# A change to a kernel

A Trainium2 kernel in Tile for eight cores. Each change is traced through the code before it is run; then its result is given, and at the end why.

## The inputs

From the reference program:

~~~python
kernel_name = 'mk_xattn_seq_d1_seqx_r4_c0a098'
~~~

The reference program's inputs, by name, type and shape, before any split over the cores:

~~~text
x: bfloat16 [2, 1024, 256]
ctx_768: bfloat16 [2, 154, 192]
L0_xattn_ln1_g: bfloat16 [256]
L0_xattn_ln1_b: bfloat16 [256]
L0_xattn_ln2_g: bfloat16 [256]
L0_xattn_ln2_b: bfloat16 [256]
L0_xattn_ln3_g: bfloat16 [256]
L0_xattn_ln3_b: bfloat16 [256]
L0_xattn_sa_wq: bfloat16 [256, 1024]
L0_xattn_sa_wk: bfloat16 [256, 1024]
L0_xattn_sa_wv: bfloat16 [256, 1024]
L0_xattn_sa_wo: bfloat16 [1024, 256]
L0_xattn_sa_bo: bfloat16 [256]
L0_xattn_ca_wq: bfloat16 [256, 1024]
L0_xattn_ca_wk: bfloat16 [192, 1024]
L0_xattn_ca_wv: bfloat16 [192, 1024]
L0_xattn_ca_wo: bfloat16 [1024, 256]
L0_xattn_ca_bo: bfloat16 [256]
L0_xattn_ff_w1: bfloat16 [256, 2048]
L0_xattn_ff_b1: bfloat16 [2048]
L0_xattn_ff_w2: bfloat16 [1024, 256]
L0_xattn_ff_b2: bfloat16 [256]
~~~

## The kernel

This version passes the check below.

~~~python
import contextlib
import functools
import concourse.bass as bass
from concourse import masks, mybir
from concourse.kernels.custom_comms.operand import DstId, remote_transfer
from concourse.libnrt import (
    TRN2_NUM_CORES_PER_NODE,
    PhysicalAddress,
    get_dma_mask_from_physical,
    logical_to_physical_core_id,
)
BF = mybir.dt.bfloat16
F32 = mybir.dt.float32
ACT = mybir.ActivationFunctionType
ALU = mybir.AluOpType
NODE = TRN2_NUM_CORES_PER_NODE
CHIP = [list(range(8))]
EPS = 1e-5
NH = 16
VW = 65
KW = 512
CW = KW + 2 * 4 * VW
def input_shard_spec():
    return {
        "x": ("core_a", ("core_b", "hbm"), None),
        "ctx_768": ("core_a", None, None),
    }
@functools.cache
def phys_table(node):
    return tuple(logical_to_physical_core_id(lg, node, trn_type="TRN2") for lg in range(NODE))
@functools.cache
def routes(node, lg, targets):
    ps = phys_table(node)
    per = min(16, min(bin(get_dma_mask_from_physical(ps[lg], ps[t])).count("1") for t in targets)) // len(targets)
    taken, out = 0, []
    for t in targets:
        free = get_dma_mask_from_physical(ps[lg], ps[t]) & ~taken
        mine = [e for e in range(16) if free >> e & 1][:per]
        assert len(mine) == per
        m = sum(1 << e for e in mine)
        taken |= m
        out.append((t, m))
    return tuple(out)
def arms_n():
    return NODE if phys_table(0) == phys_table(1) else 4 * NODE
def send_to(node, lg, targets, sem, src, dst_of):
    ps = phys_table(node)
    res = []
    for t, m in routes(node, lg, targets):
        pa = PhysicalAddress.from_phys(ps[t])
        res.append(
            remote_transfer(
                dst_ids=[DstId(rid=pa.rid, pnc=pa.pnc)],
                dma_engine_mask=m,
                remote_sem=sem,
                src=src,
                dst=dst_of(t),
            )
        )
    return res
def kernel(tc, ins, outs):
    nc = tc.nc
    I = {k.replace("L0_xattn_", ""): v for k, v in ins.items()}
    out = outs[0]
    SYNC = mybir.DependencyInfo(mybir.DependencyClass.Sync, mybir.DependencyReason.DATA)
    ENG = mybir.EngineType
    with (
        tc.sbuf_pool(name="const", bufs=1) as cp,
        tc.sbuf_pool(name="work", bufs=3) as wp,
        tc.psum_pool(name="psc", bufs=2) as pss,
        tc.psum_pool(name="psa", bufs=2) as psa,
        tc.psum_pool(name="psm", bufs=2) as psm,
        contextlib.ExitStack() as stack,
    ):
        x_sb = cp.tile([128, 2, 256], BF, name="x_sb")
        nc.sync.dma_start(out=x_sb[:], in_=I["x"].rearrange("o (t p) d -> p (o t) d", p=128))
        vec1 = cp.tile([4, 128], BF, name="vec1")
        for i, n in enumerate(("ln1_g", "ln1_b")):
            nc.scalar.dma_start(out=vec1[2 * i : 2 * i + 2, :], in_=I[n].rearrange("(a b) -> a b", b=128))
        wqkv = cp.tile([128, 3, 2, 1024], BF, name="wqkv")
        WQ = ("sa_wk", "sa_wq", "sa_wv")
        for lo, hi in ((0, 256), (256, 1024)):
            for j, n in enumerate(WQ):
                nc.sync.dma_start(out=wqkv[:, j, :, lo:hi], in_=I[n].rearrange("(k p) n -> p k n", p=128)[:, :, lo:hi])
        ctx_sb = cp.tile([77, 2, 192], BF, name="ctx_sb")
        cwk = cp.tile([96, 2, 1024], BF, name="cwk")
        cwv = cp.tile([96, 2, 1024], BF, name="cwv")
        vec2 = cp.tile([24, 128], BF, name="vec2")
        bo = cp.tile([128, 3, 256], BF, name="bo")
        wo = cp.tile([128, 8, 256], BF, name="wo")
        cwq = cp.tile([128, 2, 1024], BF, name="cwq")
        cwo = cp.tile([128, 8, 256], BF, name="cwo")
        w1 = cp.tile([128, 2, 2048], BF, name="w1")
        w2 = cp.tile([128, 8, 256], BF, name="w2")
        def late_loads(after):
            dmas = [
                (ctx_sb[:], I["ctx_768"].rearrange("o (t p) d -> p (o t) d", p=77)),
                (cwk[:], I["ca_wk"].rearrange("(k p) n -> p k n", p=96)),
                (cwv[:], I["ca_wv"].rearrange("(k p) n -> p k n", p=96)),
            ]
            for i, n in enumerate(("ln2_g", "ln2_b", "ln3_g", "ln3_b")):
                dmas.append((vec2[2 * i : 2 * i + 2, :], I[n].rearrange("(a b) -> a b", b=128)))
            dmas.append((vec2[8:24, :], I["ff_b1"].rearrange("(a b) -> a b", b=128)))
            for j, n in enumerate(("sa_bo", "ca_bo", "ff_b2")):
                dmas.append((bo[:, j], I[n][:].unsqueeze(0).to_broadcast([128, 256])))
            dmas += [
                (wo[:], I["sa_wo"].rearrange("(k p) n -> p k n", p=128)),
                (cwq[:], I["ca_wq"].rearrange("(k p) n -> p k n", p=128)),
                (cwo[:], I["ca_wo"].rearrange("(k p) n -> p k n", p=128)),
                (w1[:], I["ff_w1"].rearrange("(k p) n -> p k n", p=128)),
                (w2[:], I["ff_w2"].rearrange("(k p) n -> p k n", p=128)),
            ]
            for o, i in dmas:
                d = nc.sync.dma_start(out=o, in_=i)
                tc.add_manual_dep(d.ins, after.ins.name, SYNC, reason="after the exchange starts")
        warm = cp.tile([128, 512], BF, name="warm")
        nc.vector.memset(warm[:], 0.0)
        ident = cp.tile([128, 128], BF, name="ident")
        masks.make_identity(nc, ident[:])
        neghalf = cp.tile([128, 1], F32, name="neghalf")
        nc.gpsimd.memset(neghalf[:], -0.5)
        nc.scalar.preload_act_table(ACT.Exp)
        def ps1(shape, dt=F32):
            return psm.tile(shape, dt, tag="m", name="m")
        def pacc():
            return psa.tile([128, 512], F32, tag="acc", name="acc")
        def psc():
            return pss.tile([128, 2, 512], F32, tag="sc", name="sc")
        vec1T = cp.tile([128, 4], F32, name="vec1T")
        vec2T = cp.tile([128, 24], F32, name="vec2T")
        def ln_stats(src, name):
            st = wp.tile([128, 6], F32, tag="st", name="st")
            nc.vector.bn_stats(out=st[:], in_=src)
            mv = wp.tile([128, 2], F32, tag="mv", name="mv")
            nc.vector.bn_aggr(out=mv[:], in_=st[:])
            ve = wp.tile([128, 1], F32, tag="ve", name="ve")
            nc.vector.tensor_scalar(out=ve[:], in0=mv[:, 1:2], scalar1=EPS, scalar2=None, op0=ALU.add)
            rs = wp.tile([128, 1], F32, tag="rs", name="rs")
            nc.gpsimd.tensor_tensor(out=rs[:], in0=ve[:], in1=neghalf[:], op=ALU.pow)
            xh = wp.tile([128, 256], BF, tag="xh", name="xh")
            nc.vector.tensor_scalar(
                out=xh[:], in0=src, scalar1=mv[:, 0:1], scalar2=rs[:], op0=ALU.subtract, op1=ALU.mult
            )
            return xh
        def ln_T(xh, g, b, hT, col, act=False):
            tp = ps1([128, 2, 128], BF)
            for k in range(2):
                nc.tensor.transpose(tp[:, k], xh[:, k * 128 : k * 128 + 128], ident[:])
            for k in range(2):
                o = hT[:, k, col : col + 128]
                if act:
                    nc.scalar.activation(out=o, in_=tp[:, k], func=ACT.Identity, scale=g[:, k : k + 1], bias=b[:, k : k + 1])
                else:
                    nc.vector.tensor_scalar(out=o, in0=tp[:, k], scalar1=g[:, k : k + 1], scalar2=b[:, k : k + 1],
                                            op0=ALU.mult, op1=ALU.add)
        qT = [cp.tile([128, 2, 256], BF, name=f"qT{c}") for c in range(4)]
        kv = [cp.tile([128, CW], BF, name=f"kv{c}") for c in range(4)]
        kvr = [cp.tile([128, 3, CW], BF, name=f"kvr{c}") for c in range(4)]
        gath = [cp.tile([128, 7, 256], BF, name=f"gath{t}") for t in range(2)]
        hT = cp.tile([128, 2, 256], BF, name="hT")
        def kv_views(ap):
            kt = ap[:, 0:KW].rearrange("p (r n) -> p r n", r=2)
            va = ap[:, KW:CW].rearrange("p (t h e) -> p t h e", t=2, h=4)
            return kt, va
        for c in range(4):
            nc.gpsimd.memset(kv_views(kv[c])[1][:, :, :, 64:65], 1.0)
        v2 = cp.tile([77, 2, NH, VW], BF, name="v2")
        nc.gpsimd.memset(v2[:, :, :, 64:65], 1.0)
        def proj_k(c, j=0, dst=None, eng=None):
            kp = ps1([128, 2, 256]) if j == 0 else pacc()[:].rearrange("p (r n) -> p r n", r=2)
            for r in range(2):
                for k in range(2):
                    lo = c * 256 + r * 128
                    nc.tensor.matmul(kp[:, r], lhsT=wqkv[:, j, k, lo : lo + 128], rhs=hT[:, k],
                                     start=(k == 0), stop=(k == 1))
            if j == 0:
                nc.vector.tensor_copy(out=kv_views(kv[c])[0], in_=kp[:])
            elif c == 0:
                nc.scalar.copy(out=qT[c][:], in_=kp[:])
            else:
                nc.vector.tensor_copy(out=qT[c][:], in_=kp[:])
        def proj_v(c):
            va = kv_views(kv[c])[1]
            vp = ps1([128, 2, 256])
            for t in range(2):
                for k in range(2):
                    nc.tensor.matmul(vp[:, t], lhsT=hT[:, k, t * 128 : t * 128 + 128],
                                     rhs=wqkv[:, 2, k, c * 256 : c * 256 + 256], start=(k == 0), stop=(k == 1))
            src = vp[:].rearrange("p t (h e) -> p t h e", h=4)
            if c == 0:
                return nc.vector.tensor_copy(out=va[:, :, :, 0:64], in_=src)
            return nc.scalar.copy(out=va[:, :, :, 0:64], in_=src)
        ctxT = cp.tile([96, 2, 154], BF, name="ctxT")
        k2T = cp.tile([128, 8, 154], BF, name="k2T")
        def f_vec2():
            vps = ps1([128, 24], BF)
            nc.tensor.transpose(vps[:], vec2[:], ident[0:24, 0:24])
            nc.vector.tensor_copy(out=vec2T[:], in_=vps[:])
        def f_ctxT():
            cps = ps1([96, 2, 2, 78], BF)
            for k in range(2):
                for t in range(2):
                    nc.tensor.transpose(cps[:, k, t, 0:77], ctx_sb[:, t, k * 96 : k * 96 + 96], ident[0:77, 0:77])
            nc.vector.tensor_copy(out=ctxT[:].rearrange("p k (t n) -> p k t n", t=2), in_=cps[:, :, :, 0:77])
        def f_k2(j0, n):
            kp = ps1([128, 3, 154])
            for j in range(n):
                for k in range(2):
                    nc.tensor.matmul(kp[:, j], lhsT=cwk[:, k, (j0 + j) * 128 : (j0 + j) * 128 + 128],
                                     rhs=ctxT[:, k], start=(k == 0), stop=(k == 1))
            nc.vector.tensor_copy(out=k2T[:, j0 : j0 + n], in_=kp[:, 0:n])
        def f_v2(t, h):
            vp = ps1([77, 512])
            for k in range(2):
                nc.tensor.matmul(vp[:], lhsT=ctxT[:, k, t * 77 : t * 77 + 77], rhs=cwv[:, k, h * 512 : h * 512 + 512],
                                 start=(k == 0), stop=(k == 1))
            nc.vector.tensor_copy(out=v2[:, t, h * 8 : h * 8 + 8, 0:64],
                                  in_=vp[:].rearrange("p (h e) -> p h e", e=64))
        class Chunk:
            def __init__(self, qsel, ksel, vsel, part, oT, c):
                self.q, self.k, self.v, self.part, self.oT, self.c = qsel, ksel, vsel, part, oT, c
                self.acc = None
                self.pts = {}
            def qk(self, u, items):
                n = len(items)
                part = self.part
                sc = psc()
                for s, (r, kt) in enumerate(items):
                    for hh in range(2):
                        lo = hh * 64
                        nc.tensor.matmul(sc[0:part, hh, s * 128 : s * 128 + 128],
                                         lhsT=self.k(r, kt)[lo : lo + 64], rhs=self.q(r)[lo : lo + 64],
                                         start=True, stop=True)
                pt = wp.tile([128, 2, 512], BF, tag="pt", name="pt", bufs=12)
                nc.scalar.activation(out=pt[0:part], in_=sc[0:part], func=ACT.Exp, scale=0.125)
                self.pts[u] = (pt, items)
            def pv(self, u, last=False):
                first = self.acc is None
                if first:
                    self.acc = pacc()
                pt, items = self.pts.pop(u)
                for s, (r, kt) in enumerate(items):
                    for hh in range(2):
                        idx = r * 2 + hh
                        nc.tensor.matmul(self.acc[:, idx * VW : idx * VW + VW],
                                         lhsT=pt[0 : self.part, hh, s * 128 : s * 128 + 128], rhs=self.v(r, kt, hh),
                                         start=first, stop=last and s >= len(items) - 2, skip_group_check=True)
                        first = False
            def norm(self):
                a = self.acc[:, 0 : 4 * VW].rearrange("p (h e) -> p h e", e=VW)
                rr = wp.tile([128, 4], F32, tag="r", name="r")
                nc.vector.reciprocal(out=rr[:], in_=a[:, :, 64])
                self.o = wp.tile([128, 256], BF, tag="o", name="o")
                nc.vector.tensor_tensor(
                    out=self.o[:].rearrange("p (h e) -> p h e", e=64), in0=a[:, :, 0:64],
                    in1=rr[:].unsqueeze(2).to_broadcast([128, 4, 64]), op=ALU.mult,
                )
            def trans(self):
                tp = ps1([128, 2, 128], BF)
                for j in range(2):
                    nc.tensor.transpose(tp[:, j], self.o[:, j * 128 : j * 128 + 128], ident[:])
                nc.vector.tensor_copy(out=self.oT[:, 2 * self.c : 2 * self.c + 2], in_=tp[:])
        def self_chunk(t, c, oT):
            def src(kt):
                return kv_views(kv[c][:] if kt < 2 else kvr[c][:, kt // 2 - 1])
            return Chunk(
                lambda r: qT[c][:, r, t * 128 : t * 128 + 128],
                lambda r, kt: src(kt)[0][:, r, (kt % 2) * 128 : (kt % 2) * 128 + 128],
                lambda r, kt, hh: src(kt)[1][:, kt % 2, r * 2 + hh],
                128, oT, c,
            )
        def cross_chunk(c, q2T, oT):
            return Chunk(
                lambda r: q2T[:, 2 * c + r],
                lambda r, kt: k2T[:, 2 * c + r, kt * 77 : kt * 77 + 77],
                lambda r, kt, hh: v2[:, kt, 4 * c + 2 * r + hh],
                77, oT, c,
            )
        def out_proj(oT, w, res, dst):
            ps = ps1([128, 256])
            for j in range(8):
                nc.tensor.matmul(ps[:], lhsT=oT[:, j], rhs=w[:, j], start=(j == 0), stop=(j == 7))
            nc.vector.tensor_tensor(out=dst, in0=ps[:], in1=res, op=ALU.add)
        def T(shape, dt, name):
            return [cp.tile(shape, dt, name=f"{name}{t}") for t in range(2)]
        xb, x1, x1b, x2, x2b = (T([128, 256], F32, n) for n in ("xb", "x1", "x1b", "x2", "x2b"))
        oT, oT2, q2T, fT = (T([128, 8, 128], BF, n) for n in ("oT", "oT2", "q2T", "fT"))
        h2T, h3T = (T([128, 2, 128], BF, n) for n in ("h2T", "h3T"))
        y = T([128, 256], BF, "y")
        ge = [cp.tile([128, 8, 128], F32, name=f"ge{t}") for t in range(2)]
        def p_out1(t):
            nc.gpsimd.tensor_tensor(out=xb[t][:], in0=x_sb[:, t], in1=bo[:, 0], op=ALU.add)
            out_proj(oT[t], wo, xb[t][:], x1[t][:])
        xh2, xh3 = {}, {}
        def p_ln2a(t):
            xh2[t] = ln_stats(x1[t][:], "2")
            nc.gpsimd.tensor_tensor(out=x1b[t][:], in0=x1[t][:], in1=bo[:, 1], op=ALU.add)
        def p_ln2b(t):
            ln_T(xh2[t], vec2T[:, 0:2], vec2T[:, 2:4], h2T[t], 0)
        def p_q2(t, g):
            qp = ps1([128, 4, 128])
            for j in range(4):
                for k in range(2):
                    nc.tensor.matmul(qp[:, j], lhsT=cwq[:, k, (4 * g + j) * 128 : (4 * g + j) * 128 + 128],
                                     rhs=h2T[t][:, k], start=(k == 0), stop=(k == 1))
            nc.vector.tensor_copy(out=q2T[t][:, 4 * g : 4 * g + 4], in_=qp[:])
        def p_out2(t):
            out_proj(oT2[t], cwo, x1b[t][:], x2[t][:])
        def p_ln3a(t):
            xh3[t] = ln_stats(x2[t][:], "3")
            nc.gpsimd.tensor_tensor(out=x2b[t][:], in0=x2[t][:], in1=bo[:, 2], op=ALU.add)
        def p_ln3b(t):
            ln_T(xh3[t], vec2T[:, 4:6], vec2T[:, 6:8], h3T[t], 0)
        fps = {}
        def p_ff1(t, g):
            ps = psc()
            for half, off in ((0, 1024), (1, 0)):
                for j in range(4):
                    m = off + (4 * g + j) * 128
                    for k in range(2):
                        nc.tensor.matmul(ps[:, half, j * 128 : j * 128 + 128], lhsT=w1[:, k, m : m + 128],
                                         rhs=h3T[t][:, k], start=(k == 0), stop=(k == 1))
            fps[t, g] = ps
        def p_gelu(t, g):
            ps = fps[t, g]
            for j in range(4):
                m = 4 * g + j
                nc.scalar.activation(out=ge[t][:, m], in_=ps[:, 0, j * 128 : j * 128 + 128], func=ACT.Gelu,
                                     bias=vec2T[:, 16 + m : 17 + m])
                nc.vector.scalar_tensor_tensor(out=fT[t][:, m], in0=ps[:, 1, j * 128 : j * 128 + 128],
                                               scalar=vec2T[:, 8 + m : 9 + m], in1=ge[t][:, m],
                                               op0=ALU.add, op1=ALU.mult)
        def p_ff2(t):
            ps = ps1([128, 256])
            for m in range(8):
                nc.tensor.matmul(ps[:], lhsT=fT[t][:, m], rhs=w2[:, m], start=(m == 0), stop=(m == 7))
            nc.vector.tensor_tensor(out=y[t][:], in0=ps[:], in1=x2b[t][:], op=ALU.add)
        LOC = [(r, kt) for kt in range(2) for r in range(2)]
        REM = [[(r, kt) for kt in (2 * i, 2 * i + 1) for r in range(2)] for i in (1, 2, 3)]
        S = {(t, c): self_chunk(t, c, oT[t]) for t in range(2) for c in range(4)}
        X = {(t, c): cross_chunk(c, q2T[t], oT2[t]) for t in range(2) for c in range(4)}
        for t in range(2):
            nc.gpsimd.memset(gath[t][:], 0.0)
        cc = stack.enter_context(
            tc.collective(replica_groups=CHIP, shared_outs=[k[:] for k in kvr + gath], sems=6)
        )
        order = tc.manual_schedule(engines={ENG.PE, ENG.Activation})
        with order:
            wps = psc()
            for i in range(9):
                nc.tensor.matmul(wps[:, 0], lhsT=warm[:, 0:128], rhs=warm[:], start=True, stop=True)
            vps = ps1([128, 4], BF)
            nc.tensor.transpose(vps[:], vec1[:], ident[0:4, 0:4])
            nc.vector.tensor_copy(out=vec1T[:], in_=vps[:])
            xh = [ln_stats(x_sb[:, t], "1") for t in range(2)]
            ln_T(xh[0], vec1T[:, 0:2], vec1T[:, 2:4], hT, 0)
            ln_T(xh[1], vec1T[:, 0:2], vec1T[:, 2:4], hT, 128, act=True)
            gate = None
            pend = []
            for c in range(4):
                for part in range(3):
                    if part == 0:
                        proj_k(c)
                    elif part == 1:
                        proj_k(c, 1)
                    else:
                        g = proj_v(c)
                        if c == 2:
                            gate = g
                        pend += [(0, c), (1, c)]
                    if part != 1 and (c or part == 2) and part != 2 and pend:
                        k = pend.pop(0)
                        S[k].qk(0, LOC)
                    elif part == 2 and c and pend:
                        k = pend.pop(0)
                        S[k].qk(0, LOC)
            for k in pend:
                S[k].qk(0, LOC)
        late_loads(gate)
        for arm in tc.SwitchCoreId([ENG.Pool], n=arms_n()):
            lg, node = arm.logical, arm.node_id_4 & 1
            base = lg - lg % 4
            targets = tuple(base + (lg + d) % 4 for d in (1, 2, 3))
            for c in range(4):
                cc.remote_dma_fused(
                    send_to(node, lg, targets, cc.sems[c].sem, kv[c][:], lambda t: kvr[c][:, (lg - t - 1) % 4])
                )
        for c in range(4):
            cc.wait_inc(cc.sems[c], 15, acquire=[kvr[c][:]])
        fill0 = [f_ctxT, f_vec2] + [lambda j=j, n=n: f_k2(j, n) for j, n in ((0, 3), (3, 3), (6, 2))]
        fill0 += [lambda t=t, h=h: f_v2(t, h) for t in range(2) for h in range(2)]
        fill1 = [lambda: p_out1(0), lambda: p_ln2a(0), None, None, lambda: p_ln2b(0), lambda: p_q2(0, 0), lambda: p_q2(0, 1)]
        fills = {(0, 1, 1): fill0, (1, 1, 1): fill1}
        with tc.manual_schedule(engines={ENG.PE, ENG.Activation}):
            units = [(t, c, u) for t in range(2) for c in range(4) for u in (1, 2, 3)]
            queue = []
            trans = []
            def finish_unit(i):
                t, c, u = units[i]
                ch = S[t, c]
                if u == 1:
                    ch.pv(0)
                ch.pv(u, last=(u == 3))
                if u == 3:
                    ch.norm()
                    trans.append((i + 1, ch))
                while trans and trans[0][0] <= i:
                    trans.pop(0)[1].trans()
            for i, (t, c, u) in enumerate(units):
                S[t, c].qk(u, REM[u - 1])
                queue += fills.pop((t, c, u), [])
                if i >= 2:
                    finish_unit(i - 2)
                if queue:
                    f = queue.pop(0)
                    if f:
                        f()
            for f in queue:
                if f:
                    f()
            X[0, 0].qk(0, LOC)
            finish_unit(len(units) - 2)
            X[0, 1].qk(0, LOC)
            finish_unit(len(units) - 1)
            def cross_done(t, c):
                X[t, c].pv(0, last=True)
                X[t, c].norm()
            cross_done(0, 0)
            X[0, 2].qk(0, LOC)
            for _, ch in trans:
                ch.trans()
            p_out1(1)
            p_ln2a(1)
            cross_done(0, 1)
            X[0, 3].qk(0, LOC)
            X[0, 0].trans()
            cross_done(0, 2)
            X[0, 1].trans()
            cross_done(0, 3)
            X[0, 2].trans()
            p_ln2b(1)
            p_q2(1, 0)
            p_q2(1, 1)
            X[0, 3].trans()
            X[1, 0].qk(0, LOC)
            X[1, 1].qk(0, LOC)
            p_out2(0)
            p_ln3a(0)
            cross_done(1, 0)
            X[1, 2].qk(0, LOC)
            cross_done(1, 1)
            X[1, 3].qk(0, LOC)
            X[1, 0].trans()
            p_ln3b(0)
            cross_done(1, 2)
            X[1, 1].trans()
            cross_done(1, 3)
            p_ff1(0, 0)
            p_gelu(0, 0)
            X[1, 2].trans()
            p_ff1(0, 1)
            p_gelu(0, 1)
            X[1, 3].trans()
            p_out2(1)
            p_ln3a(1)
            p_ff2(0)
            p_ln3b(1)
            for g in range(2):
                p_ff1(1, g)
                p_gelu(1, g)
            p_ff2(1)
        def gather(t):
            for arm in tc.SwitchCoreId([ENG.Pool], n=arms_n()):
                lg, node = arm.logical, arm.node_id_4 & 1
                r, root = lg % 8, lg - lg % 8
                if r:
                    for tt in t:
                        cc.remote_dma_fused(
                            send_to(node, lg, (root,), cc.sems[4 + tt].sem, y[tt][:], lambda _: gath[tt][:, r - 1])
                        )
                else:
                    cc.wait_entry_barrier(synchronizes=[gath[tt][:] for tt in t])
                    for tt in t:
                        cc.wait_inc(cc.sems[4 + tt], 3 * 16 + 4 * 8, acquire=[gath[tt][:]])
            for tt in t:
                o = out.rearrange("b (c t p) d -> t p (b c) d", t=2, p=128)[tt]
                nc.sync.dma_start(out=o[:, 0], in_=y[tt][:])
                nc.sync.dma_start(out=o[:, 1:8], in_=gath[tt][:])
        gather((0, 1))
~~~

## The check

Each version is built for the chip and then run in the instruction-level simulator with its race detector on. The run must end, and the outputs must be finite and agree with the reference within bounds. A version can fail by a data race, a semaphore race, a deadlock, NaN or inf, wrong values, a read of memory that it has not written, or a refusal by the build. The simulator fills memory that was never written with NaN and refuses most reads of bytes that still belong to an earlier tile. Tile gives a tile its slot at its first write; tiles of one tag take their slots in the order in which the code first writes them, while other ready work may be reordered; a deadlock over slots is found when the kernel is built.

## Change 1, to the kernel above

~~~diff
--- before.py
+++ after.py
@@ -344,6 +344,7 @@
         cc = stack.enter_context(
             tc.collective(replica_groups=CHIP, shared_outs=[k[:] for k in kvr + gath], sems=6)
         )
+        CH = [(0, 0), (1, 0), (0, 1), (0, 2), (1, 1), (0, 3), (1, 2), (1, 3)]
         order = tc.manual_schedule(engines={ENG.PE, ENG.Activation})
         with order:
             wps = psc()
@@ -365,7 +366,7 @@
                         proj_k(c, 1)
                     else:
                         g = proj_v(c)
-                        if c == 2:
+                        if c == 3:
                             gate = g
                         pend += [(0, c), (1, c)]
                     if part != 1 and (c or part == 2) and part != 2 and pend:
@@ -376,6 +377,8 @@
                         S[k].qk(0, LOC)
             for k in pend:
                 S[k].qk(0, LOC)
+            S[CH[0]].pv(0)
+            S[CH[1]].pv(0)
         late_loads(gate)
         for arm in tc.SwitchCoreId([ENG.Pool], n=arms_n()):
             lg, node = arm.logical, arm.node_id_4 & 1
@@ -390,25 +393,25 @@
         fill0 = [f_ctxT, f_vec2] + [lambda j=j, n=n: f_k2(j, n) for j, n in ((0, 3), (3, 3), (6, 2))]
         fill0 += [lambda t=t, h=h: f_v2(t, h) for t in range(2) for h in range(2)]
         fill1 = [lambda: p_out1(0), lambda: p_ln2a(0), None, None, lambda: p_ln2b(0), lambda: p_q2(0, 0), lambda: p_q2(0, 1)]
-        fills = {(0, 1, 1): fill0, (1, 1, 1): fill1}
+        fills = {(1, 1): fill0, (7, 1): fill1}
         with tc.manual_schedule(engines={ENG.PE, ENG.Activation}):
-            units = [(t, c, u) for t in range(2) for c in range(4) for u in (1, 2, 3)]
+            units = [(i, u) for i in range(8) for u in (1, 2, 3)]
             queue = []
             trans = []
             def finish_unit(i):
-                t, c, u = units[i]
-                ch = S[t, c]
-                if u == 1:
-                    ch.pv(0)
+                n, u = units[i]
+                ch = S[CH[n]]
+                if u == 2 and 0 < n < 7:
+                    S[CH[n + 1]].pv(0)
                 ch.pv(u, last=(u == 3))
                 if u == 3:
                     ch.norm()
                     trans.append((i + 1, ch))
                 while trans and trans[0][0] <= i:
                     trans.pop(0)[1].trans()
-            for i, (t, c, u) in enumerate(units):
-                S[t, c].qk(u, REM[u - 1])
-                queue += fills.pop((t, c, u), [])
+            for i, (n, u) in enumerate(units):
+                S[CH[n]].qk(u, REM[u - 1])
+                queue += fills.pop((n, u), [])
                 if i >= 2:
                     finish_unit(i - 2)
                 if queue:
~~~

### Trace

1. The diff, in order.
 - `CH` is a new list of eight (t, c) pairs. It touches no memory.
 - `if c == 3:` moves `gate` from the third value projection's copy to the fourth's. It touches the dependency of the sync-queue loads in `late_loads`.
 - `S[CH[0]].pv(0)` and `S[CH[1]].pv(0)` join the end of the first scheduled block. They touch two PSUM tiles of tag `acc`, two `pt` tiles and `kv[0]`.
 - `fills` keys become (1, 1) and (7, 1), and `units` becomes (position in `CH`, u).
 - `finish_unit` drops `pv(0)` at u == 1 and issues `S[CH[n + 1]].pv(0)` at u == 2 for 0 < n < 7. This touches `acc` slots, `pt` lifetimes and accumulation starts.
 - The unit loop indexes `S[CH[n]]` and pops fills by (n, u).

2. Is `CH` a full permutation? It holds (0,0), (1,0), (0,1), (0,2), (1,1), (0,3), (1,2), (1,3): four entries with t = 0 and c = 0..3, four with t = 1 and c = 0..3. Every key of `S` occurs once.

3. The gate. For c = 3, `proj_v` returns `nc.scalar.copy(...)`, the same kind of instruction on the same engine as for c = 2. Could a load now wait on something that needs a load? The copy needs `vp`, that is `hT` and `wqkv`, both written before `late_loads`. Of the tiles of pool `const`, the first block reads `x_sb`, `vec1`, `vec1T`, `neghalf`, `wqkv`, `hT`, `warm`, `ident`, `kv` and `qT`. None of `ctx_sb`, `cwk`, `vec2`, `bo` or the later weights is read there, nor by the two added `pv(0)`. The edge points backwards in time only, so no cycle forms. The sync queue's earlier DMAs are issued before the gated ones.

4. Do the added `pv(0)` find their scores? `pend` by hand: c = 0 appends (0,0) and (1,0) with no pop; c = 1 part 0 pops (0,0), part 2 appends two and pops (1,0). c = 2 pops (0,1) and (1,1), c = 3 pops (0,2) and (1,2), and the trailing `for k in pend` handles (0,3) and (1,3). So `pts[0]` exists for all eight before `S[CH[0]].pv(0)`. `LOC` has kt in {0, 1}, so `src(kt)` selects `kv[0]`, not the remote `kvr`. Its value columns come from `proj_v(0)` and its ones column from the gpsimd memset. The later `remote_dma_fused` only reads `kv[c]`, so reading it here adds no write conflict.

5. Does each chunk get `pv(0)` exactly once? Positions 0 and 1: the first block. Position 2: at (1, 2). Position 3: at (2, 2). The last, position 7: at (6, 2). At n = 0 and n = 7 the condition is false. A second call would fail on `self.pts.pop(u)`; none occurs. In `finish_unit` the call for position n + 1 happens at unit 3n + 1, ahead of `pv(1)` of that position at unit 3n + 3. Local tokens are therefore added once, and the start flag falls in `pv(0)`.

6. The `acc` slots are the dangerous place: `psa` has two, and now two chunks hold accumulators at once. The first block's four query projections also use `acc`. Each is released by its copy into `qT[c]`, on ScalarE for c = 0 and VectorE for the rest, none of which depends on later PE work. `CH[0]` and `CH[1]` then take both slots.
 - First trip: units 0, 1, 2 run `pv(1)`, `pv(2)`, `pv(3)` of `CH[0]`, then `norm`, its last reader of `acc`. No allocation occurs.
 - Unit 3: `pv(1)` of `CH[1]`. Unit 4: `CH[2].pv(0)` needs a third tile and takes the slot of `CH[0]`, whose `norm` was emitted at unit 2.
 - Middle: unit 13 is (4, 2), `CH[5].pv(0)`. Live are `CH[4]` and the new one; `CH[3]` was normalised at unit 11.
 - Last: unit 19 allocates `CH[7]`; `CH[5]` was normalised at unit 17. Unit 20 frees `CH[6]`, unit 23 frees `CH[7]`.
 - `cross_done(0, 0)` then takes a slot already released.
 
 Had n = 0 also preallocated, three would be live; `0 < n` prevents that. PE's fixed order never waits on a later `norm`.

7. Do two open accumulators disturb each other's accumulate bits? Each is `[128, 512]` F32, one whole 2 KiB bank. The Trainium skill's PSUM page says a first matmul clears bits over its own bank and written quadrants only. `start=first` is true once per bank; the other three column groups find clear bits and overwrite, then add. Opening `CH[2]` in one bank leaves the partial sum of `CH[1]` in the other. VectorE's `norm` reads one bank while PE writes another, and reuse of a bank waits on the release that follows `norm`.

8. `pt` slots: 12. After the first block eight were written and two consumed, leaving six. The loop keeps at most three remote ones outstanding before `finish_unit(i - 2)`: i = 2 gives 6 + 3 = 9. Position 2's local tile is freed at unit 4 and so on, so the count falls from there. The added calls free tiles earlier, not later. The tail has at most two remote tiles plus cross tiles, again below 12.

9. Do the fills meet their inputs? `fill0` is queued at (1, 1), i = 3: nine entries popped at i = 3..11, so `ctxT`, `vec2T`, `k2T` and `v2` are complete long before `X[0, 0].qk`. `fill1` is queued at (7, 1), i = 21. `p_out1(0)` reads all of `oT[0]`, the riskiest moved read. Its last chunk, (0, 3), is position 5, unit 17. `norm` is emitted at unit 17 and `trans` was queued for 18, issued by `finish_unit(18)` at i = 20. That is one trip before `p_out1(0)`. (0, 2) is position 3, done earlier. The remaining `fill1` entries run at i = 22, 23 and in the flush loop, so `q2T[0]` is written before `X[0, 0].qk(0, LOC)`.

10. `oT[1]`: (1, 2) is position 6, unit 20, transposed at unit 21. (1, 3) is unit 23, left in `trans` as (24, ch), and transposed by `for _, ch in trans` ahead of `p_out1(1)`. Tag `o` (three slots) holds at most two tiles between `norm` and `trans`; the cross chunk (0, 0) joins (1, 3) there without exceeding three.

11. Remote data: `cc.wait_inc(cc.sems[c], 15, acquire=[kvr[c][:]])` stands for all four c before the second block. Reading order c = 0, 0, 1, 2, 1, 3, 2, 3 needs nothing beyond those acquires. No semaphore count changes. The names `n`, `t`, `c` rebound by the loop are not captured late: `fill0` binds defaults and `finish_unit` unpacks its own `n`.

12. Weighing: slots, starts, fills and the gate all close on printed lines, and no operand shape or engine changes. The riskiest new access is the early `acc` reuse by `S[CH[n + 1]].pv(0)`, closed by `0 < n < 7` together with `ch.norm()` at u == 3 of the position before. The one thing not visible is how the builder carries an open PSUM tile across the Pool switch, which engages only Pool. The forecast is a pass.

Verdict before the run: it passes the check (chance of passing: 90 in 100).

### Result

The version passed the check.

## Why change 1 passed

A near version read memory that it had not written, or went out of bounds:

~~~text
concourse.bass_interp.WorkerFailure: Worker process crashed during simulation: 1 (exit code 1), 2 (exit code 1), 4 (exit code 1), 5 (exit code 1), 6 (exit code 1), 7 (exit code 1), 8 (exit code 1)
Worker 1 raised RuntimeError: Attempt to read data for sbuf tensor oT0_176 (id: 52) accessed memory that's uninitialized
(The other workers' errors are in this exception's `raised`, and on stderr.)
~~~

From that version to this one:

~~~diff
--- before.py
+++ after.py
@@ -394,5 +394,5 @@
         fill0 += [lambda t=t, h=h: f_v2(t, h) for t in range(2) for h in range(2)]
         fill1 = [lambda: p_out1(0), lambda: p_ln2a(0), None, None, lambda: p_ln2b(0), lambda: p_q2(0, 0), lambda: p_q2(0, 1)]
-        fills = {(1, 1): fill0, (6, 2): fill1}
+        fills = {(1, 1): fill0, (7, 1): fill1}
         with tc.manual_schedule(engines={ENG.PE, ENG.Activation}):
             units = [(i, u) for i in range(8) for u in (1, 2, 3)]
~~~

The easiest place to break is the read of `oT[0]` by `p_out1(0)`, whose `out_proj` multiplies all eight slices `oT[:, j]`. The new order `CH` puts the last t = 0 chunk, (0, 3), at position 5, so its final unit is 17. `finish_unit(17)` runs at i = 19, emits `norm` and appends `(i + 1, ch)`. The `trans` that writes slices 6 and 7 comes in `finish_unit(18)`, at i = 20.

`fills = {(1, 1): fill0, (7, 1): fill1}` queues `fill1` at i = 21. `fill0` has nine entries, gone by i = 11, so `p_out1(0)` is issued at i = 21, after the write.

The near version used `(6, 2)`, which is i = 19. The queue was empty, so `p_out1(0)` followed `finish_unit(17)` directly, one trip before the last transpose. Its message names `oT0_176` as "uninitialized", which fits slices 6 and 7 with nothing written. Only that key differs between the versions.

The rule comes from the code and the message: a read issued ahead of the write of its bytes has no producer to depend on. The two `acc` slots also suffice: `pv(0)` of the next chunk comes at u == 2, after the previous chunk's `norm`.

On a chip. No chip run of this version is shown, and a pass in the simulator leaves that open.

The trace in hindsight. The forecast was right. Step 9 decided it: it places the last transpose at i = 20 and the read at i = 21, and recounting confirms both.

Step 6 is false in "Had n = 0 also preallocated, three would be live". For n = 0 the call would be `S[CH[1]].pv(0)`, already made by step 5's count, so `self.pts.pop(u)` would find no key 0; no third accumulator would open. Step 12 repeats this by crediting `0 < n < 7` with protecting the slots; that test stops the second call and `CH[8]`. Two slots suffice because `pv(0)` of the next chunk comes after the previous chunk's `norm`.

Step 11 counts `t` and `c` among the names that the loop rebinds; the changed loop binds only `i`, `n` and `u`, and its conclusion stands.

Step 12 also left open how an open PSUM tile crosses the Pool switch; the pass settles that for build and simulator.

To carry over. When a unit order is permuted and side work is keyed to a position in it, count the trip at which each input's last write is issued, delays included (here the transpose one unit after `norm`), and check that the reader is issued later.
